# A change to a kernel

A Trainium2 kernel in raw Bass. Each change is traced through the code before it is run; then its result is given, and at the end why.

## The inputs

The reference program's inputs, by name, type and shape:

~~~text
x: float32 [3125, 256]
src: int32 [53125]
dst: int32 [53125]
L0_gnn_W: float32 [256, 256]
L0_gnn_att_src: float32 [4, 64]
L0_gnn_att_dst: float32 [4, 64]
L0_gnn_bias: float32 [256]
L0_ffn_router_w1: float32 [256, 128]
L0_ffn_router_b1: float32 [128]
L0_ffn_router_w2: float32 [128, 6]
L0_ffn_router_b2: float32 [6]
L0_ffn_expert_w1: float32 [6, 256, 256]
L0_ffn_expert_b1: float32 [6, 256]
L0_ffn_expert_w2: float32 [6, 256, 256]
L0_ffn_expert_b2: float32 [6, 256]
L0_ffn_expert_w3: float32 [6, 256, 256]
L0_ffn_expert_b3: float32 [6, 256]
~~~

## The kernel

This version passes the check below. Parts that the changes do not touch are left out, as marked.

~~~python
import concourse.bass as bass
from concourse import mybir
from collections import namedtuple
from contextlib import ExitStack
N, D, H, C = 3125, 256, 4, 64
NW, NP = 25, 125
E_IN = 53125
NT = 18
EC = 128 * NT
BLK = 8
NCOL = 416
NB_P = NCOL // BLK
# ... lines 13 to 15 left out
HC = C + 1
ROW = H * HC
K2 = D // 128
EX, RH = 6, 128
BIG = 1.0e30
EPS = 1e-5
SLOPE = 0.2
# ... lines 23 to 35 left out
NF = len(FFN)
N_FA = NF - 1
BEFORE_SPREAD, BEFORE_SUM, BEFORE_RUNS, BEFORE_MAXIMA = 2, 10, 17, NF - 2
PEX_AFTER, E2_AFTER = ("l1", 1), ("l2", 2)
Win = namedtuple("Win", "w q half")
# ... lines 41 to 44 left out
def gat_ffn(nc, x, src, dst, w_gnn, att_src, att_dst, gnn_bias, rw1, rb1, rw2, rb2,
            ew1, eb1, ew2, eb2, ew3, eb3, out):
    f32, bf16, i32, u32 = mybir.dt.float32, mybir.dt.bfloat16, mybir.dt.int32, mybir.dt.uint32
    ALU, ACT, AX = mybir.AluOpType, mybir.ActivationFunctionType, mybir.AxisListType
    ctx = ExitStack()
    with ctx:
        def sb(name, shape, dt=f32):
            return ctx.enter_context(nc.sbuf_tensor(name, shape, dt))
# ... lines 53 to 61 left out
        iota_n = sb("iota_n", [128, NP])
        wbase = sb("wbase", [128, NW + 1])
        pass_step = sb("pass_step", [1, NW])
        iota_e = sb("iota_e", [NP, 8])
# ... lines 66 to 79 left out
        X = work[0:NP, 0:NW * D].rearrange("p (t d) -> p t d", d=D)
        xw = sb("xw", [NP, 2, D])
        HS = sb("HS", [NP, NW, ROW + H])
# ... lines 83 to 88 left out
        MSG = work[:, NT * 128:NT * (128 + ROW)].rearrange("p (j r) -> p j r", r=ROW)
# ... lines 90 to 99 left out
        MAIN_T, EXTRA_T = pass_tiles("m"), pass_tiles("x")
        row_same = sb("row_same", [H, 256])
        row_pen = sb("row_pen", [H, 256])
# ... lines 103 to 108 left out
        nval = sb("nval", [NP, 2, H])
# ... lines 110 to 112 left out
        lold = sb("lold", [NP, H])
        own = sb("own", [NP, H])
        fac = sb("fac", [NP, H])
        al = sb("al", [128, NT, H])
        lr = sb("lr", [128, NT, H])
        ev = sb("ev", [128, NT, H])
        st = sb("st", [NP, ROW])
        rden = sb("rden", [NP, H])
        gat = sb("gat", [NP, D])
        terms = sb("terms", [NP, EX + 3, D])
        xn = sb("xn", [NP, 2, D])
        stats = sb("stats", [NP, NW, 6])
        mean = sb("mean", [NP, NW])
        rs = sb("rs", [NP, NW])
        rv = sb("rv", [NP, NW])
        rt = sb("rt", [NP, NW])
        mv = sb("mv", [NP, 2])
        xT = sb("xT", [128, 2, K2, NP])
        rhid = sb("rhid", [RH, NP])
        h1 = sb("h1", [128, 2, K2, NP])
# ... lines 133 to 162 stand in the diff
        unsorted = sb("unsorted", [1, 1], i32)
        g_flat = G[0:NP, :, :, :].rearrange("p q j r -> p (q j r)")
        hs_flat = HS[:, :, :].rearrange("p w r -> p (w r)")
        keys_in = o_flat[0:NP, 0:SORT_KEYS].bitcast(i32)
        keys, key_no = hs_flat[:, 0:SORT_KEYS], hs_flat[:, SORT_KEYS:2 * SORT_KEYS]
        below = g_flat[:, NT * ROW:NT * ROW + SORT_KEYS]
        edge_no, rank, threshold, n_below, rank_i = (
            g_flat[:, 8 * ROW + i * SQ:8 * ROW + (i + 1) * SQ] for i in range(5))
        rank_i = rank_i.bitcast(i32)
        move_to = sb("move_to", [NP, 1], i32)
        move = sb("move", [NP, 2], i32)
# ... lines 174 to 206 left out
        s_chain = sem("s_chain")
        s_tick = sem("s_tick")
# ... lines 209 to 224 left out
        s_out = [sem("s_out0"), sem("s_out1")]
        s_x1 = sem("s_x1")
        s_piece = sem("s_piece")
        s_fa = sem("s_fa")
        s_fd = sem("s_fd")
        s_done = sem("s_done")
        s_lgm = sem("s_lgm")
        s_pex = sem("s_pex")
        s_gap = sem("s_gap")
        s_e2 = sem("s_e2")
        s_wts = sem("s_wts")
        Sems = namedtuple("Sems", "onehot ob turned ot cand row ends back mid mids nval spread old fac zed ev den "
                                  "msg agg merged")
        def pass_sems(s):
            return Sems(*[sem(f"s_{n}_{s}") for n in Sems._fields])
        MAIN_S, EXTRA_S = pass_sems("m"), pass_sems("x")
# ... lines 241 to 243 left out
        def row(t, w):
            return t[:, bass.ds(w, 1), :].rearrange("p a d -> p (a d)")
        def most_passes(eng):
            eng.wait_ge(s_plan, 1)
            return eng.value_load(plan[0:1, 2 * NW:2 * NW + 1], min_val=1, max_val=NW)
        def is_unsorted(eng):
            eng.wait_ge(s_order, 1)
            return eng.value_load(unsorted[0:1, 0:1], min_val=0, max_val=128)
        def extras(eng, most, x, w, body):
            with eng.If(most > 1):
                n = eng.value_load(plan[0:1, bass.ds(NW + w, 1)], min_val=1, max_val=NW)
                with eng.If(n > 1):
                    with eng.Fori(1, n) as c:
                        body(eng.snap(x), c)
                        eng.reg_add(x, x, 1)
        def windows(body):
            def run(eng):
                body(Win(0, 0, 0), False, True, True)
                with eng.Fori(0, (NW - 3) // 2) as i:
                    body(Win(i * 2 + 1, 1, i), True, True, True)
                    body(Win(i * 2 + 2, 0, i + 1), True, True, True)
                body(Win(NW - 2, 1, (NW - 2) // 2), True, True, False)
                body(Win(NW - 1, 0, (NW - 1) // 2), True, False, False)
            return run
        def val(eng, v):
            return v if isinstance(v, int) else eng.to_reg(v)
        def counter(eng, name):
            x = eng.alloc_register(name)
            eng.reg_mov(x, 0)
            return x
        @block.sync
        def _(sp):
# ... lines 276 to 278 left out
            def load_steps(steps):
                for c, d in steps:
                    for a, b in HALVES:
                        sp.dma_start(X[a:b, c:d, :], xv[a:b, c:d, :]).then_inc(s_x[c // X_STEP], 16)
# ... lines 283 to 287 left out
            sp.dma_start(edges[E_IN:E_PAD, :].rearrange("(p s) k -> p (s k)", p=3),
                         pads[:, :, :].rearrange("p s k -> p (s k)")).then_inc(s_edged, 16)
# ... lines 290 to 306 left out
            for c, d in STEPS:
                sp.wait_ge(s_hs, d)
                for a, b in HALVES:
                    sp.dma_start(tv[a:b, c:d, :], HS[a:b, c:d, 0:ROW]).then_inc(s_table, 16)
# ... lines 311 to 323 left out
            def window(v, prev, nxt, nxt2):
                if nxt2:
                    gathered, seen = val(sp, 16 * NT * (v.half + 1)), val(sp, v.w + 1)
                    e0 = first_edge(v.w + 2)
                    sp.wait_ge(s_gath[v.q], gathered)
                    sp.wait_ge(MAIN_S.onehot, seen)
                    load(e0, v.q)
                def extra(n, c):
                    e0 = first_edge(v.w)
                    start = nc.s_assert_within(e0 + c * (2 * EC), 0, 2 * BLK * NB, skip_runtime_bounds_check_because=
                                               "a pass starts before the window's last edge")
                    start, main, before = offset(start), val(sp, v.w + 1), val(sp, n + 1)
                    sp.wait_ge(MAIN_S.merged, main)
                    sp.wait_ge(EXTRA_S.merged, before)
                    sp.dma_start(XEI[:, :, :].rearrange("p j k -> p (j k)"),
                                 edge_list[bass.ds(start, 2 * EC)].rearrange("(p j) -> p j", p=128))\
                        .then_inc(s_xload, 16)
                extras(sp, most, x_no, v.w, extra)
                if nxt:
                    if prev:
                        used = val(sp, v.w)
                    at = offset((v.w + 1) * (NP * D))
                    if prev:
                        sp.wait_ge(s_x1, used)
                    load_x(at, 1 - v.q)
                if prev:
                    store(v.w - 1, 1 - v.q)
            def store(w, q):
                done, at = val(sp, w + 1), offset(w * (NP * D))
                sp.wait_ge(s_done, done)
                sp.dma_start(out_list[bass.ds(at, NP * D)].rearrange("(p d) -> p d", p=NP), yo[:, q, :]).then_inc(s_out[q], 16)
            def load_x(at, q):
                sp.dma_start(xw[:, q, :], x_list[bass.ds(at, NP * D)].rearrange("(p d) -> p d", p=NP)).then_inc(s_xw[q], 16)
            load(first_edge(0), 0)
            load(first_edge(1), 1)
            load_x(0, 0)
            windows(window)(sp)
            store(NW - 1, (NW - 1) % 2)
            sp.wait_ge(s_out[0], 16 * ((NW + 1) // 2))
            sp.wait_ge(s_out[1], 16 * (NW // 2))
            sp.wait_ge(s_table, 32 * len(STEPS))
        @block.gpsimd
        def _(pool):
            pool.memset(pads[:, :, 0:1], 0).then_inc(s_const, 1)
            pool.memset(pads[:, :, 1:2], PAD_DST).then_inc(s_const, 1)
# ... lines 369 to 376 left out
            def hold():
                pool.tensor_tensor(tick[:, :], tick[:, :], tick[:, :], ALU.mult).then_inc(s_tick, 1)
                pool.wait_ge(s_tick, 1)
                pool.sem_clear(s_tick)
# ... lines 381 to 388 left out
            with pool.If(is_unsorted(pool) > 0):
# ... lines 390 to 395 left out
                with pool.Fori(0, SQ) as s:
                    pool.tensor_copy(move_to[:, :], rank_i[:, bass.ds(s, 1)]).then_inc(s_tick, 1)
                    pool.tensor_copy(move[:, :], pairs_in[:, bass.ds(s, 1), :].rearrange("p a k -> p (a k)"))\
                        .then_inc(s_tick, 1)
                    pool.wait_ge(s_tick, 2)
                    pool.sem_clear(s_tick)
# ... lines 402 to 404 left out
                    hold()
                pool.tensor_tensor(tick[:, :], tick[:, :], tick[:, :], ALU.mult).then_inc(s_sorted, 1)
            most = most_passes(pool)
            x_no = counter(pool, "x_pool")
            pool.wait_ge(s_table, 32 * len(STEPS))
            def gather(idx, q, done):
                for j in range(NT):
# ... lines 412 to 417 stand in the diff
                    pool.wait_ge(s_load[1 - v.q], loaded)
                    hold()
                    if prev:
                        pool.wait_ge(MAIN_S.msg, used)
                        hold()
                    gather(EI[:, 1 - v.q, :, :], 1 - v.q, s_gath[1 - v.q])
                def extra(n, c):
                    pool.wait_ge(s_xload, (n + 1) * 16)
                    hold()
                    gather(XEI, v.q, s_xgath)
# ... lines 428 to 436 stand in the diff
            links = [0]
            def link(ins):
# ... lines 439 to 444 stand in the diff
            def settle():
                link(v_.memset(scrap[:, :], 0.0))
                relink()
            def relink():
                dve.sem_clear(s_chain)
                links[0] = 0
            def rsqrt(r, var, v, t):
                link(v_.tensor_scalar(v, var, EPS, None, ALU.add))
                link(v_.tensor_scalar(r.bitcast(i32), v.bitcast(i32), -0.5, 1597463007.0, ALU.mult, ALU.add))
                link(v_.tensor_scalar(v, v, -0.5, None, ALU.mult))
                for _ in range(3):
# ... lines 456 to 461 stand in the diff
                link(v_.tensor_copy(parts[1], left))
                return lambda: v_.tensor_tensor(parts[2], left, parts[1], ALU.subtract)
            dve.wait_ge(s_ein, 32)
            tell(v_.tensor_copy(pairs_in[:, :, 0], src_in), s_pairs, 1)
            tell(v_.tensor_copy(pairs_in[:, :, 1], dst_in), s_pairs, 2)
            for t in (MAIN_T, EXTRA_T):
                link(v_.memset(t["same"][:, 0:1], 0.0))
                link(v_.memset(t["first"][:, 0:1], 1.0))
# ... lines 470 to 476 stand in the diff
                for a in range(2):
                    link(v_.tensor_tensor(att_tmp[:, :, :], wk[:, :, 0:C], att[:, a, :, :], ALU.mult))
                    to = wk[:, :, C:HC].rearrange("p h c -> p (h c)") if a == 0 else wx[:, k, ROW:ROW + H]
                    tell(v_.tensor_reduce(to, att_tmp[:, :, :], AX.X, ALU.add), s_wx, 2 * k + a + 1)
# ... lines 481 to 483 left out
            tell(v_.tensor_reduce(descended[:, :], descents, AX.X, ALU.max), s_descents, 1)
            dve.wait_ge(s_descsum, 1)
            tell(v_.tensor_copy(unsorted[:, :], bank(2)[0:1, 0:1]), s_order, 1)
            relink()
            with dve.If(is_unsorted(dve) > 0):
                tell(v_.memset(rank, 0.0), s_keys_used, 1)
                dve.wait_ge(s_numbers, 2)
                with dve.Fori(0, SORT_CHUNKS) as c:
# ... lines 492 to 527 left out
            for i, (c, d) in enumerate(STEPS):
                dve.wait_ge(s_x[i], 32)
                for t in range(c, d):
                    v_.bn_stats(row(stats, t), row(X, t)).then_inc(s_stats, 1)
# ... lines 532 to 544 left out
            def keep_h(t, q):
                dve.wait_ge(s_h0, t + 1)
                tell(v_.tensor_copy(row(HS, t), PS[0:NP, 2 + q, 0:ROW + H]), s_hs, t + 1)
            normalise(0, 0)
            normalise(1, 1)
            with dve.Fori(0, (NW - 2) // 4) as i:
# ... lines 551 to 557 left out
                    dve.wait_ge(s_xt0, t + 1)
                    normalise(t + 2, t % 2)
                keep_h(t, t % 2)
            most = most_passes(dve)
# ... lines 562 to 602 stand in the diff
            def runs(t, n, S):
                dve.wait_ge(S.back, n + 1)
                link(v_.tensor_copy(t["mid"][:, NT:NT + 2, :], p_back))
                parts = [t["mid_b"][:, :, s, :] for s in range(PARTS)]
                tell(split(parts, t["mid"][:, :, :], t["mid"][:, :, :])(), S.mid, n + 1)
            def maxima(w, n, first, S):
                hs = row(HS, w)
                a_dst = hs[:, ROW:ROW + H]
# ... lines 611 to 617 stand in the diff
                link(v_.scalar_tensor_tensor(nmax[:, :], cmid[:, 0:H], cnone[:, :], old, ALU.add, ALU.max))
                link(v_.tensor_tensor(cmax[:, :], nmax[:, :], a_dst, ALU.add))
                link(v_.scalar_tensor_tensor(nval[:, 1, :], cmax[:, :], SLOPE, cmax[:, :], ALU.mult, ALU.max))
# ... lines 621 to 655 stand in the diff
                if not first:
                    dve.wait_ge(S.merged, n + 2)
                    settle()
            def finish(w, q, half):
                dve.wait_ge(MAIN_S.merged, w + 1)
                s3 = st[:, :].rearrange("p (h c) -> p h c", c=HC)
                link(v_.tensor_scalar(rden[:, :], s3[:, :, C], 1e-16, None, ALU.add))
                link(v_.reciprocal(rden[:, :], rden[:, :]))
                link(v_.tensor_tensor(gat[:, :].rearrange("p (h c) -> p h c", c=C), s3[:, :, 0:C],
                                      rden[:, :].unsqueeze(2).broadcast_to([NP, H, C]), ALU.mult))
# ... lines 666 to 675 stand in the diff
            def route_logits(u):
                m = piece("logits")
                dve.wait_ge(s_piece, u * NF + m + 1)
                tell(v_.tensor_tensor(lg[:, :], bank(m)[0:NP, 0:EX], rb2_b[:, :], ALU.add), s_fd, u + 1)
                link(v_.tensor_reduce(lmx[:, :], lg[:, :], AX.X, ALU.max))
# ... lines 681 to 712 stand in the diff
                if prev:
                    route_best(w - 1)
                if nxt:
                    n = Win(w + 1, 1 - q, v.half + q)
                    dve.wait_ge(s_load[n.q], 16 * (n.half + 1))
                    edges_of(T, EI[:, n.q, :, :], O[:, n.q, :, :], n.w, n.w, S)
                if prev:
                    route_weights(w - 1)
                if nxt:
                    dve.wait_ge(s_gath[n.q], 16 * NT * (n.half + 1))
                    candidates(T, G[:, n.q, :, :], n.w, S)
                merge(w, w, True, S)
                def extra(n, c):
                    S, T = EXTRA_S, EXTRA_T
                    dve.wait_ge(s_xload, (n + 1) * 16)
                    edges_of(T, XEI, O[:, q, :, :], w, n, S)
                    dve.wait_ge(s_xgath, (n + 1) * (16 * NT))
                    candidates(T, G[:, q, :, :], n, S)
# ... lines 731 to 738 stand in the diff
                if nxt:
                    across(w + 1, S)
                finish(w, q, v.half)
                dve.wait_ge(s_x1, w + 1)
                if nxt:
# ... lines 744 to 754 stand in the diff
            dve.wait_ge(s_gath[0], 16 * NT)
            candidates(MAIN_T, G[:, 0, :, :], 0, MAIN_S)
            across(0, MAIN_S)
            runs(MAIN_T, 0, MAIN_S)
            maxima(0, 0, True, MAIN_S)
            body = window
            body(Win(0, 0, 0), False, True, True)
            body(Win(1, 1, 0), True, True, True)
            body(Win(2, 0, 1), True, True, True)
            with dve.Fori(1, (NW - 3) // 2) as i:
                body(Win(i * 2 + 1, 1, i), True, True, True)
                body(Win(i * 2 + 2, 0, i + 1), True, True, True)
            body(Win(NW - 2, 1, (NW - 2) // 2), True, True, False)
            body(Win(NW - 1, 0, (NW - 1) // 2), True, False, False)
# ... lines 769 to 775 stand in the diff
                return nc.scalar.activation(o, i, ACT.Copy)
            for k in range(K2):
                act.dma_start(wx[:, k, 0:ROW].rearrange("p (h c) -> p h c", c=HC)[:, :, 0:C],
                              w_gnn[128 * k:128 * k + 128, :].rearrange("p (h c) -> p h c", c=C))\
                    .then_inc(s_wg, 16)
            for a, v in enumerate((att_src, att_dst)):
                act.dma_start(att[:, a, :, :].rearrange("p h c -> p (h c)"),
                              v.rearrange("h c -> (h c)").partition_broadcast(128)).then_inc(s_wg, 16)
            act.dma_start(brows[0:2 * EX, :], eb1.rearrange("e (k p) -> (e k) p", p=128)).then_inc(s_wb, 16)
            act.dma_start(brows[2 * EX:4 * EX, :], eb2.rearrange("e (k p) -> (e k) p", p=128))\
                .then_inc(s_wb, 16)
            act.dma_start(brows[4 * EX:4 * EX + 1, :], rb1.unsqueeze(0)).then_inc(s_wb, 16)
# ... lines 788 to 798 left out
            copy(bcols[:, :], bank(0)[:, 0:4 * EX + 1]).then_inc(s_bc, 1)
# ... lines 800 to 809 left out
            def narrow(q, n, S):
                act.wait_ge(S.onehot, n + 1)
# ... lines 812 to 817 left out
            def factor(n, S):
                act.wait_ge(S.old, n + 1)
                nc.scalar.activation(fac[:, :], lold[:, :], ACT.Exp).then_inc(S.fac, 1)
            def exponentials(n, S):
                act.wait_ge(S.zed, n + 1)
                nc.scalar.activation(ev[:, :, :], lr[:, :, :], ACT.Exp).then_inc(S.ev, 1)
                act.wait_ge(S.ev, n + 1)
                copy(MSG[:, :, :].rearrange("p j (h c) -> p j h c", c=HC)[:, :, :, C],
                     ev[:, :, :]).then_inc(S.den, 1)
            def take(u, m):
                kind, e = FFN[m]
                act.wait_ge(s_piece, u * NF + m + 1)
                if kind == "turn":
                    ins = copy(xT[:, 0, :, :].rearrange("p k n -> p (k n)"), bank(m)[:, 0:K2 * NP])
                elif kind == "hidden":
                    ins = nc.scalar.activation(rhid[:, :], bank(m)[:, 0:NP], ACT.Relu,
                                               bias=bcols[:, 4 * EX:4 * EX + 1])
# ... lines 835 to 840 stand in the diff
                                               scale=wa[:, e:e + 1])
                else:
                    for f in range(K2):
                        to = h1[:, e % 2, f, :] if kind == "l1" else h2[:, e, f, :]
                        col = (2 * EX if kind == "l2" else 0) + 2 * e + f
                        ins = nc.scalar.activation(to, bank(m)[:, f * NP:(f + 1) * NP], ACT.Relu,
                                                   bias=bcols[:, col:col + 1])
                ins.then_inc(s_fa, 1)
            def takes(u, a, b):
                for m in range(a, b):
                    if FFN[m][0] != "logits":
# ... lines 852 to 858 stand in the diff
            def window(v, prev, nxt, nxt2):
                w = v.w
                if prev:
                    takes(w - 1, 0, BEFORE_SPREAD)
                exponentials(w, MAIN_S)
                factor(w, MAIN_S)
                if prev:
                    takes(w - 1, BEFORE_SPREAD, BEFORE_SUM)
                def extra(n, c):
                    narrow(v.q, n, EXTRA_S)
                    transposed(n, EXTRA_S)
                    exponentials(n, EXTRA_S)
                    factor(n, EXTRA_S)
                extras(act, most, x_no, w, extra)
                if nxt:
                    narrow(1 - v.q, w + 1, MAIN_S)
                    transposed(w + 1, MAIN_S)
                if prev:
                    takes(w - 1, BEFORE_SUM, NF)
# ... lines 878 to 882 left out
        def _(pe):
# ... lines 884 to 937 left out
            def to_row(t, n, S):
                pe.wait_ge(S.cand, n + 1)
                for k in range(2):
                    for v in range(2):
                        last = nc.tensor.transpose(p_row[:, v, k:256:2], t["cand"][:, k, v, :], ident[:, :])
                last.then_inc(S.row, 1)
# ... lines 944 to 949 left out
            def maxima(t, n, S):
                pe.wait_ge(S.mid, n + 1)
# ... lines 952 to 956 left out
            def spread(n, S):
                pe.wait_ge(S.nval, n + 1)
# ... lines 959 to 963 left out
            def aggregate(q, n, S):
                pe.wait_ge(S.msg, n + 1)
# ... lines 966 to 969 left out
            def pieces(u, a, b, first=False):
                for m in range(a, b):
# ... lines 972 to 974 left out
                    elif m >= 3:
                        pe.wait_ge(s_fa, u * N_FA + taken(m - 3))
                    elif m == 0 and not first:
                        pe.wait_ge(s_fa, u * N_FA)
                    ps = bank(m)
                    def ready(kind2, e2=0):
                        pe.wait_ge(s_fa, u * N_FA + taken(piece(kind2, e2)))
# ... lines 982 to 1000 left out
                    elif kind == "turn_w":
                        pe.wait_ge(s_wts, u + 1)
# ... lines 1003 to 1013 left out
            def window(v, prev, nxt, nxt2):
                w, q = v.w, v.q
                first = isinstance(w, int) and w == 1
                if prev:
                    pieces(w - 1, 0, BEFORE_SPREAD, first)
                spread(w, MAIN_S)
                if prev:
                    pieces(w - 1, BEFORE_SPREAD, BEFORE_SUM)
                aggregate(q, w, MAIN_S)
                def extra(n, c):
                    to_row(EXTRA_T, n, EXTRA_S)
                    transposed(n, EXTRA_S)
                    from_row(n, EXTRA_S)
                    maxima(EXTRA_T, n, EXTRA_S)
                    spread(n, EXTRA_S)
                    aggregate(q, n, EXTRA_S)
                extras(pe, most, x_no, w, extra)
                if nxt:
                    to_row(MAIN_T, w + 1, MAIN_S)
                    transposed(w + 1, MAIN_S)
                if prev:
                    pieces(w - 1, BEFORE_SUM, BEFORE_RUNS)
                if nxt:
                    from_row(w + 1, MAIN_S)
                if prev:
                    pieces(w - 1, BEFORE_RUNS, BEFORE_MAXIMA)
                if nxt:
                    maxima(MAIN_T, w + 1, MAIN_S)
                if prev:
                    pieces(w - 1, BEFORE_MAXIMA, NF)
            to_row(MAIN_T, 0, MAIN_S)
            transposed(0, MAIN_S)
            from_row(0, MAIN_S)
            maxima(MAIN_T, 0, MAIN_S)
            window(Win(0, 0, 0), False, True, True)
            window(Win(1, 1, 0), True, True, True)
            window(Win(2, 0, 1), True, True, True)
            with pe.Fori(1, (NW - 3) // 2) as i:
                window(Win(i * 2 + 1, 1, i), True, True, True)
                window(Win(i * 2 + 2, 0, i + 1), True, True, True)
            window(Win(NW - 2, 1, (NW - 2) // 2), True, True, False)
            window(Win(NW - 1, 0, (NW - 1) // 2), True, False, False)
            pieces(NW - 1, 0, NF)
_INS = ["x", "src", "dst", "L0_gnn_W", "L0_gnn_att_src", "L0_gnn_att_dst", "L0_gnn_bias", "L0_ffn_router_w1",
        "L0_ffn_router_b1", "L0_ffn_router_w2", "L0_ffn_router_b2", "L0_ffn_expert_w1", "L0_ffn_expert_b1",
        "L0_ffn_expert_w2", "L0_ffn_expert_b2", "L0_ffn_expert_w3", "L0_ffn_expert_b3"]
def kernel(**inputs):
    import numpy as _np
    import concourse.bacc as _bacc
# ... lines 1063 to 1070 left out
    args.append(nc.dram_tensor("out_0_dram", (N, D), _mybir.dt.float32, kind="ExternalOutput").ap())
# ... lines 1072 to 1074 left out
~~~

## The check

Each version is built for the chip and then run in the instruction-level simulator with its race detector on. The run must end, and the outputs must be finite and agree with the reference within bounds. A version can fail by a data race, a semaphore race, a deadlock, NaN or inf, wrong values, a read of memory that it has not written, or a refusal by the build. The simulator fills memory that was never written with NaN and refuses most reads of bytes that still belong to an earlier tile.

## Change 1, to the kernel above

~~~diff
--- before.py
+++ after.py
@@ -133,30 +133,31 @@
         h2 = sb("h2", [128, EX, K2, NP])
         lg = sb("lg", [NP, EX])
         lmx = sb("lmx", [NP, 1])
-        pex = sb("pex", [NP, EX])
+        pex = sb("pex", [NP, 8])
         psm = sb("psm", [NP, 1])
-        prob = sb("prob", [NP, 8])
         top = sb("top", [NP, 8])
         topi = sb("topi", [NP, 8], u32)
         topf = sb("topf", [NP, 2])
         gap = sb("gap", [NP, 1])
         e2 = sb("e2", [NP, 1])
-        pw = sb("pw", [NP, 2])
+        pw = sb("pw", [NP, 1])
         wa = sb("wa", [NP, 8])
         wb = sb("wb", [NP, 8])
         wT = sb("wT", [8, NP])
+        partial = sb("partial", [NP, 4, D])
         yo = sb("yo", [NP, 2, D])
         pairs_in = G[0:NP, 0, 0:4, :].rearrange("p a b -> p (a b)")[:, 0:2 * SQ].bitcast(i32).rearrange(
             "p (s k) -> p s k", k=2)
         src_in = G[0:NP, 1, 0:4, :].rearrange("p a b -> p (a b)")[:, 0:SQ].bitcast(i32)
         dst_in = G[0:NP, 1, 0:4, :].rearrange("p a b -> p (a b)")[:, SQ:2 * SQ].bitcast(i32)
         n_pad = E_PAD - E_IN
-        pads = sb("pads", [3, n_pad // 3, 2], i32)
         pairs = G[:, 0, 4:8, :].rearrange("p a b -> p (a b)")[:, 0:2 * NCOL].bitcast(i32).rearrange(
             "p (s k) -> p s k", k=2)
         o_flat = O[:, :, :, :].rearrange("p q j n -> p (q j n)")
         below_w = o_flat[:, 0:2 * NW * NB_P].rearrange("p (k w b) -> p k w b", k=2, b=NB_P)
         pass_of = o_flat[0:1, 0:NW * NW].rearrange("p (w c) -> p w c", c=NW)
+        pads = o_flat[0:3, 2 * NW * NB_P:2 * NW * NB_P + 2 * (n_pad // 3)].bitcast(i32).rearrange(
+            "p (s k) -> p s k", k=2)
         next_pair = sb("next_pair", [128, 2], i32)
         descents = o_flat[:, 0:NCOL]
         descended = sb("descended", [128, 1])
@@ -412,6 +413,22 @@
                     pool.indirect_dma_start(
                         G[:, q, j, :], None, table,
                         bass.IndirectOffsetOnAxis(ap=idx[:, j, 0:1], axis=0)).then_inc(done, 16)
+            def combine(u, q, half):
+                terms_in, kept = val(pool, (u + 1) * N_FA), half
+                if not (isinstance(half, int) and half == 0):
+                    kept = val(pool, half * 16)
+                    pool.wait_ge(s_out[q], kept)
+                    hold()
+                pool.wait_ge(s_fa, terms_in)
+                hold()
+                four = partial[:, :, :]
+                for n, (o, a, b) in enumerate((
+                        (four, terms[:, q:q + 4, :], terms[:, q + 4:q + 8, :]),
+                        (four[:, 0:2, :], four[:, 0:2, :], four[:, 2:4, :]))):
+                    pool.tensor_tensor(o, a, b, ALU.add).then_inc(s_tick, 1)
+                    pool.wait_ge(s_tick, n + 1)
+                pool.sem_clear(s_tick)
+                pool.tensor_tensor(yo[:, q, :], four[:, 0, :], four[:, 1, :], ALU.add).then_inc(s_done, 1)
             def window(v, prev, nxt, nxt2):
                 if nxt:
                     loaded, used = val(pool, 16 * (v.half + v.q + 1)), val(pool, v.w)
@@ -428,9 +445,21 @@
                     pool.wait_ge(EXTRA_S.msg, n + 1)
                     hold()
                 extras(pool, most, x_no, v.w, extra)
+                if not isinstance(v.w, int) or v.w >= 2:
+                    combine(v.w - 2, v.q, v.half - 1)
             pool.wait_ge(s_load[0], 16)
             gather(EI[:, 0, :, :], 0, s_gath[0])
-            windows(window)(pool)
+            window(Win(0, 0, 0), False, True, True)
+            window(Win(1, 1, 0), True, True, True)
+            window(Win(2, 0, 1), True, True, True)
+            window(Win(3, 1, 1), True, True, True)
+            window(Win(4, 0, 2), True, True, True)
+            with pool.Fori(2, (NW - 3) // 2) as i:
+                window(Win(i * 2 + 1, 1, i), True, True, True)
+                window(Win(i * 2 + 2, 0, i + 1), True, True, True)
+            window(Win(NW - 2, 1, (NW - 2) // 2), True, True, False)
+            window(Win(NW - 1, 0, (NW - 1) // 2), True, False, False)
+            combine(NW - 2, 1, (NW - 2) // 2)
         @block.vector
         def _(dve):
             v_ = nc.vector
@@ -439,6 +468,9 @@
                 links[0] += 1
                 ins.then_inc(s_chain, 1)
                 dve.wait_ge(s_chain, links[0])
+            def note(ins):
+                links[0] += 1
+                ins.then_inc(s_chain, 1)
             def tell(ins, done, n):
                 ins.then_inc(done, 1)
                 dve.wait_ge(done, n)
@@ -456,6 +488,13 @@
                     link(v_.tensor_tensor(t, r, r, ALU.mult))
                     link(v_.tensor_tensor(t, t, v, ALU.mult))
                     link(v_.scalar_tensor_tensor(r, t, 1.5, r, ALU.add, ALU.mult))
+            def rsqrt_column(r, var, v, t):
+                link(v_.tensor_scalar(v, var, EPS, None, ALU.add))
+                link(v_.tensor_scalar(r.bitcast(i32), v.bitcast(i32), -0.5, 1597463007.0, ALU.mult, ALU.add))
+                link(v_.tensor_scalar(v, v, -0.5, None, ALU.mult))
+                for _ in range(3):
+                    link(v_.scalar_tensor_tensor(t, r, r, v, ALU.mult, ALU.mult))
+                    link(v_.scalar_tensor_tensor(r, t, 1.5, r, ALU.add, ALU.mult))
             def split(parts, t, left):
                 link(v_.tensor_copy(parts[0], t))
                 link(v_.tensor_tensor(left, t, parts[0], ALU.subtract))
@@ -470,7 +509,7 @@
                 link(v_.memset(t["inside"][:, NT - 1:NT], 0.0))
             link(v_.memset(row_same[:, 0:1], 0.0))
             link(v_.memset(row_end[:, 255:256], 1.0))
-            tell(v_.memset(prob[:, EX:8], -1.0), EXTRA_S.merged, 1)
+            tell(v_.memset(pex[:, EX:8], -1.0), EXTRA_S.merged, 1)
             dve.wait_ge(s_wg, 64)
             for k in range(K2):
                 wk = wx[:, k, 0:ROW].rearrange("p (h c) -> p h c", c=HC)
@@ -562,41 +601,41 @@
             x_no = counter(dve, "x_dve")
             def edges_of(t, ei, o, w, n, S):
                 link(v_.tensor_scalar(t["dstf"][:, :], ei[:, :, 1], wbase[:, bass.ds(w, 1)], None, ALU.subtract))
-                tell(v_.tensor_tensor(o, iota_n[:, :].unsqueeze(1).broadcast_to([128, NT, NP]),
+                v_.tensor_tensor(o, iota_n[:, :].unsqueeze(1).broadcast_to([128, NT, NP]),
                                  t["dstf"][:, :].unsqueeze(2).broadcast_to([128, NT, NP]),
-                                 ALU.is_equal), S.onehot, n + 1)
+                                 ALU.is_equal).then_inc(S.onehot, 1)
+                note(v_.tensor_copy(t["cand"][:, :, 1, :],
+                                    t["dstf"][:, 0:NT:NT - 1].unsqueeze(2).broadcast_to([128, 2, H])))
                 link(v_.tensor_tensor(t["same"][:, 1:NT], t["dstf"][:, 1:NT], t["dstf"][:, 0:NT - 1],
                                       ALU.is_equal))
-                link(v_.tensor_scalar(t["pen"][:, :, :], t["same"][:, :].unsqueeze(1).broadcast_to([128, H, NT]),
+                note(v_.tensor_scalar(t["pen"][:, :, :], t["same"][:, :].unsqueeze(1).broadcast_to([128, H, NT]),
                                  -1.0, BIG, ALU.add, ALU.mult))
                 link(v_.tensor_tensor_scan(t["first"][:, 1:NT], t["same"][:, 1:NT], t["same"][:, 1:NT], 1.0,
                                            ALU.mult, ALU.mult))
+                note(v_.tensor_scalar(t["fa"][:, :, :],
+                                      t["first"][:, :].unsqueeze(1).broadcast_to([128, H, NT]),
+                                      -1.0, BIG, ALU.add, ALU.mult))
                 link(v_.tensor_scalar(t["inside"][:, 0:NT - 1], t["first"][:, 0:NT - 1], -1.0, None, ALU.add))
                 link(v_.scalar_tensor_tensor(t["inside"][:, 0:NT - 1], t["same"][:, 1:NT], -1.0,
                                              t["inside"][:, 0:NT - 1], ALU.add, ALU.mult))
             def candidates(t, g, n, S):
                 gv = g.rearrange("p j (h c) -> p h j c", c=HC)[:, :, :, C]
+                note(v_.tensor_copy(t["mid"][:, 0:NT, H], t["inside"][:, :]))
                 link(v_.tensor_copy(t["a"][:, :, :], gv))
                 flat = "p h j -> p (h j)"
+                note(v_.tensor_tensor(t["fa"][:, :, :], t["fa"][:, :, :], t["a"][:, :, :], ALU.add))
                 link(v_.tensor_tensor_scan(t["run"][:, :, :].rearrange(flat), t["pen"][:, :, :].rearrange(flat),
                                            t["a"][:, :, :].rearrange(flat), -BIG, ALU.add, ALU.max))
-                link(v_.tensor_scalar(t["fa"][:, :, :],
-                                      t["first"][:, :].unsqueeze(1).broadcast_to([128, H, NT]),
-                                      -1.0, BIG, ALU.add, ALU.mult))
-                link(v_.tensor_tensor(t["fa"][:, :, :], t["fa"][:, :, :], t["a"][:, :, :], ALU.add))
                 link(v_.tensor_copy(t["cand"][:, 1, 0, :], t["run"][:, :, NT - 1]))
-                link(v_.tensor_copy(t["cand"][:, :, 1, :],
-                                    t["dstf"][:, 0:NT:NT - 1].unsqueeze(2).broadcast_to([128, 2, H])))
-                tell(v_.tensor_reduce(t["cand"][:, 0, 0, :], t["fa"][:, :, :], AX.X, ALU.max), S.cand, n + 1)
+                v_.tensor_reduce(t["cand"][:, 0, 0, :], t["fa"][:, :, :], AX.X, ALU.max).then_inc(S.cand, 1)
                 link(v_.tensor_tensor(t["mid"][:, 0:NT, 0:H], t["run"][:, :, :].rearrange("p h j -> p j h"),
                                  t["inside"][:, :].unsqueeze(2).broadcast_to([128, NT, H]), ALU.mult))
-                link(v_.tensor_copy(t["mid"][:, 0:NT, H], t["inside"][:, :]))
             def across(n, S):
                 dve.wait_ge(S.row, n + 1)
                 values, nodes = p_row[:, 0, :], p_row[:, 1, :]
                 link(v_.tensor_copy(row_run[:, :], nodes))
                 link(v_.tensor_tensor(row_same[:, 1:256], row_run[:, 1:256], row_run[:, 0:255], ALU.is_equal))
-                link(v_.tensor_scalar(row_pen[:, :], row_same[:, :], -1.0, BIG, ALU.add, ALU.mult))
+                note(v_.tensor_scalar(row_pen[:, :], row_same[:, :], -1.0, BIG, ALU.add, ALU.mult))
                 link(v_.tensor_scalar(row_end[:, 0:255], row_same[:, 1:256], -1.0, 1.0, ALU.mult, ALU.add))
                 link(v_.tensor_tensor_scan(row_run[:, :], row_pen[:, :], values, -BIG, ALU.add, ALU.max))
                 tell(v_.tensor_tensor(row_run[:, :], row_run[:, :], row_end[:, :], ALU.mult), S.ends, n + 1)
@@ -611,7 +650,7 @@
                 old = hs[:, 0:ROW].rearrange("p (h c) -> p h c", c=HC)[:, :, C] if first else nmax[:, :]
                 if not first:
                     link(v_.tensor_copy(lold[:, :], nval[:, 1, :]))
-                link(v_.tensor_copy(nval[:, 0, :], a_dst))
+                note(v_.tensor_copy(nval[:, 0, :], a_dst))
                 dve.wait_ge(S.mids, n + 1)
                 link(v_.tensor_reduce(cmid[:, :], p_mid.rearrange("p (s c) -> p c s", s=PARTS), AX.X, ALU.add))
                 link(v_.tensor_scalar(cnone[:, :], cmid[:, H:H + 1], -1.0, BIG, ALU.add, ALU.mult))
@@ -621,35 +660,36 @@
                 lo = split([nval_b[:, s, :, :] for s in range(PARTS)], nval[:, :, :], nv[:, :, :])
                 relink()
                 lo().then_inc(S.nval, 1)
-            def rescale(w, n, first, S):
+            def exponents(t, w, n, first, S):
+                hs = row(HS, w)
+                a_src = hs[:, 0:ROW].rearrange("p (h c) -> p h c", c=HC)[:, :, C]
                 if first:
-                    hs = row(HS, w)
-                    a_src = hs[:, 0:ROW].rearrange("p (h c) -> p h c", c=HC)[:, :, C]
                     link(v_.tensor_tensor(own[:, :], a_src, hs[:, ROW:ROW + H], ALU.add))
-                    link(v_.scalar_tensor_tensor(lold[:, :], own[:, :], SLOPE, own[:, :], ALU.mult, ALU.max))
-                tell(v_.tensor_tensor(lold[:, :], lold[:, :], nval[:, 1, :], ALU.subtract), S.old, n + 1)
-            def exponents(t, n, S):
+                    note(v_.scalar_tensor_tensor(lold[:, :], own[:, :], SLOPE, own[:, :], ALU.mult, ALU.max))
                 dve.wait_ge(S.spread, n + 1)
                 link(v_.tensor_reduce(spd[:, :, :, :].rearrange("p j k h -> p j (k h)"),
                                       p_spread.rearrange("p j s c -> p j c s"), AX.X, ALU.add))
+                v_.tensor_tensor(lold[:, :], lold[:, :], nval[:, 1, :], ALU.subtract).then_inc(S.old, 1)
                 link(v_.tensor_tensor(al[:, :, :], t["a"][:, :, :].rearrange("p h j -> p j h"),
                                       spd[:, :, 0, :], ALU.add))
                 link(v_.scalar_tensor_tensor(lr[:, :, :], al[:, :, :], SLOPE, al[:, :, :], ALU.mult, ALU.max))
                 link(v_.tensor_tensor(lr[:, :, :], lr[:, :, :], spd[:, :, 1, :], ALU.subtract))
-                tell(v_.tensor_scalar(lr[:, :, :], lr[:, :, :], 0.0, None, ALU.min), S.zed, n + 1)
+                v_.tensor_scalar(lr[:, :, :], lr[:, :, :], 0.0, None, ALU.min).then_inc(S.zed, 1)
             def messages(g, n, S):
                 dve.wait_ge(S.ev, n + 1)
-                tell(v_.tensor_tensor(MSG[:, :, :].rearrange("p j (h c) -> p (j h) c", c=HC)[:, :, 0:C],
+                v_.tensor_tensor(MSG[:, :, :].rearrange("p j (h c) -> p (j h) c", c=HC)[:, :, 0:C],
                                  g.rearrange("p j (h c) -> p (j h) c", c=HC)[:, :, 0:C],
                                  ev[:, :, :].rearrange("p j h -> p (j h)").unsqueeze(2)
-                                 .broadcast_to([128, NT * H, C]), ALU.mult), S.msg, n + 1)
+                                 .broadcast_to([128, NT * H, C]), ALU.mult).then_inc(S.msg, 1)
             def merge(w, n, first, S):
                 dve.wait_ge(S.fac, n + 1)
                 s3 = st[:, :].rearrange("p (h c) -> p h c", c=HC)
                 old = row(HS, w)[:, 0:ROW].rearrange("p (h c) -> p h c", c=HC) if first else s3
-                link(v_.tensor_tensor(s3, old, fac[:, :].unsqueeze(2).broadcast_to([NP, H, HC]), ALU.mult))
+                n_c = C if first else HC
                 if first:
-                    link(v_.tensor_copy(s3[:, :, C], fac[:, :]))
+                    note(v_.tensor_copy(s3[:, :, C], fac[:, :]))
+                link(v_.tensor_tensor(s3[:, :, 0:n_c], old[:, :, 0:n_c],
+                                      fac[:, :].unsqueeze(2).broadcast_to([NP, H, n_c]), ALU.mult))
                 relink()
                 dve.wait_ge(S.agg, n + 1)
                 v_.tensor_tensor(st[:, :], st[:, :], p_sum, ALU.add).then_inc(S.merged, 1)
@@ -666,10 +706,12 @@
                 link(v_.tensor_tensor(gat[:, :], gat[:, :], gbias[:, :], ALU.add))
                 dve.wait_ge(s_xw[q], 16 * (half + 1))
                 x1 = terms[:, q * (EX + 2), :]
+                if not (isinstance(w, int) and w < 2):
+                    dve.wait_ge(s_done, w - 1)
                 link(v_.scalar_tensor_tensor(x1, gat[:, :], 0.0, xw[:, q, :], ALU.max, ALU.add))
                 link(v_.bn_stats(stats[:, 0, :], x1))
                 link(v_.bn_aggr(mv[:, :], stats[:, 0, :]))
-                rsqrt(rs[:, 0:1], mv[:, 1:2], rv[:, 0:1], rt[:, 0:1])
+                rsqrt_column(rs[:, 0:1], mv[:, 1:2], rv[:, 0:1], rt[:, 0:1])
                 relink()
                 v_.tensor_scalar(xn[:, 0, :], x1, mv[:, 0:1], rs[:, 0:1],
                                  ALU.subtract, ALU.mult).then_inc(s_x1, 1)
@@ -681,32 +723,32 @@
                 tell(v_.tensor_scalar(lg[:, :], lg[:, :], lmx[:, :], None, ALU.subtract), s_lgm, u + 1)
             def route_best(u):
                 dve.wait_ge(s_pex, u + 1)
-                link(v_.tensor_reduce(psm[:, :], pex[:, :], AX.X, ALU.add))
-                link(v_.reciprocal(psm[:, :], psm[:, :]))
-                link(v_.tensor_scalar(prob[:, 0:EX], pex[:, :], psm[:, :], None, ALU.mult))
-                link(v_.max(top[:, :], prob[:, :]))
-                link(v_.max_index(topi[:, :], top[:, :], prob[:, :]))
-                tell(v_.tensor_tensor(gap[:, :], top[:, 1:2], top[:, 0:1], ALU.subtract), s_gap, u + 1)
-                link(v_.tensor_copy(topf[:, :], topi[:, 0:2]))
+                note(v_.tensor_reduce(psm[:, :], pex[:, 0:EX], AX.X, ALU.add))
+                link(v_.max(top[:, :], pex[:, :]))
+                note(v_.reciprocal(psm[:, :], psm[:, :]))
+                note(v_.max_index(topi[:, :], top[:, :], pex[:, :]))
+                link(v_.tensor_tensor(gap[:, :], top[:, 1:2], top[:, 0:1], ALU.subtract))
+                note(v_.tensor_copy(topf[:, :], topi[:, 0:2]))
+                v_.tensor_tensor(gap[:, :], gap[:, :], psm[:, :], ALU.mult).then_inc(s_gap, 1)
             def route_weights(u):
+                link(v_.tensor_scalar(wb[:, :], iota_e[:, :], topf[:, 0:1], None, ALU.is_equal))
                 dve.wait_ge(s_e2, u + 1)
-                link(v_.tensor_scalar(pw[:, 0:1], e2[:, :], 1.0, None, ALU.add))
-                link(v_.reciprocal(pw[:, 0:1], pw[:, 0:1]))
-                link(v_.tensor_tensor(pw[:, 1:2], e2[:, :], pw[:, 0:1], ALU.mult))
-                link(v_.tensor_scalar(wa[:, :], iota_e[:, :], topf[:, 0:1], pw[:, 0:1], ALU.is_equal, ALU.mult))
-                link(v_.tensor_scalar(wb[:, :], iota_e[:, :], topf[:, 1:2], pw[:, 1:2], ALU.is_equal, ALU.mult))
-                tell(v_.tensor_tensor(wa[:, :], wa[:, :], wb[:, :], ALU.add), s_wts, u + 1)
-            def combine(u, q, half):
-                dve.wait_ge(s_fa, (u + 1) * N_FA)
-                if half is not None:
-                    dve.wait_ge(s_out[q], 16 * half)
+                note(v_.tensor_scalar(pw[:, :], e2[:, :], 1.0, None, ALU.add))
+                link(v_.tensor_scalar(wa[:, :], iota_e[:, :], topf[:, 1:2], e2[:, :], ALU.is_equal, ALU.mult))
+                note(v_.reciprocal(pw[:, :], pw[:, :]))
+                link(v_.tensor_tensor(wa[:, :], wa[:, :], wb[:, :], ALU.add))
+                tell(v_.tensor_scalar(wa[:, :], wa[:, :], pw[:, :], None, ALU.mult), s_wts, u + 1)
+            def combine_last():
+                u, q = NW - 1, (NW - 1) % 2
+                dve.wait_ge(s_fa, NW * N_FA)
+                dve.wait_ge(s_done, NW - 1)
+                dve.wait_ge(s_out[q], 16 * (u // 2))
                 v_.tensor_reduce(yo[:, q, :], terms[:, q:q + EX + 2, :].rearrange("p s d -> p d s"), AX.X,
                                  ALU.add).then_inc(s_done, 1)
             def window(v, prev, nxt, nxt2):
                 w, q = v.w, v.q
                 S, T = MAIN_S, MAIN_T
-                exponents(T, w, S)
-                rescale(w, w, True, S)
+                exponents(T, w, w, True, S)
                 if prev:
                     route_logits(w - 1)
                 messages(G[:, q, :, :], w, S)
@@ -731,8 +773,7 @@
                     across(n, S)
                     runs(T, n, S)
                     maxima(w, n, False, S)
-                    exponents(T, n, S)
-                    rescale(w, n, False, S)
+                    exponents(T, w, n, False, S)
                     messages(G[:, q, :, :], n, S)
                     merge(w, n, False, S)
                 extras(dve, most, x_no, w, extra)
@@ -744,11 +785,6 @@
                     runs(T, w + 1, S)
                 if nxt:
                     maxima(w + 1, w + 1, True, S)
-                if prev:
-                    first_use = isinstance(v.half, int) and (w - 1) < 2
-                    combine(w - 1, 1 - q, None if first_use else prev_half(v))
-            def prev_half(v):
-                return v.half if v.q else v.half - 1
             dve.wait_ge(s_wb, 16 * 7)
             dve.wait_ge(s_load[0], 16)
             edges_of(MAIN_T, EI[:, 0, :, :], O[:, 0, :, :], 0, 0, MAIN_S)
@@ -769,7 +805,7 @@
             route_logits(NW - 1)
             route_best(NW - 1)
             route_weights(NW - 1)
-            combine(NW - 1, (NW - 1) % 2, (NW - 1) // 2)
+            combine_last()
         @block.scalar
         def _(act):
             def copy(o, i):
@@ -835,6 +871,8 @@
                 elif kind == "turn_w":
                     ins = copy(wT[:, :], bank(m)[0:8, 0:NP])
                 elif kind == "bias3":
+                    if not (isinstance(u, int) and u == 0):
+                        act.wait_ge(s_done, u)
                     ins = copy(terms[:, 1, :], bank(m)[0:NP, 0:D])
                 elif kind == "l3":
                     ins = nc.scalar.activation(terms[:, 2 + e, :], bank(m)[0:NP, 0:D], ACT.Copy,
@@ -852,7 +890,7 @@
                         take(u, m)
                     if FFN[m] == PEX_AFTER:
                         act.wait_ge(s_lgm, u + 1)
-                        nc.scalar.activation(pex[:, :], lg[:, :], ACT.Exp).then_inc(s_pex, 1)
+                        nc.scalar.activation(pex[:, 0:EX], lg[:, :], ACT.Exp).then_inc(s_pex, 1)
                     if FFN[m] == E2_AFTER:
                         act.wait_ge(s_gap, u + 1)
                         nc.scalar.activation(e2[:, :], gap[:, :], ACT.Exp).then_inc(s_e2, 1)
~~~

### Trace

**Step 1. Hunks in order.**
- `pex` widens to [NP,8], `prob` goes, `pw` shrinks, `partial` [NP,4,D] is new, and `pads` becomes a view of `o_flat`.
- Pool gains `combine` (reads `terms`, writes `partial`, `yo`; uses `s_out`, `s_fa`, `s_tick`, `s_done`), and its windows are peeled to 4.
- DVE gains `note` (increments `s_chain`, no wait) and `rsqrt_column`. The -1 memset moves to `pex`.
- `edges_of`, `candidates`, `across`, `maxima`: several `link`/`tell` become `note` or a bare increment; `cand`, `fa`, `mid` writes move.
- `rescale` folds into `exponents`; `messages` loses its wait; `merge` splits its columns.
- `finish` waits `s_done`; `route_best` and `route_weights` are rewritten; `combine` leaves DVE, and `combine_last` remains.
- ACT: `bias3` waits `s_done`; exp writes `pex[:, 0:EX]`.

**Step 2. Space and `pads`.** `partial` adds 4096 bytes per partition; the total cannot be formed from the printed lines. `pads` starts at element 2*25*52 = 2600 of 2*18*125 = 4500, behind `below_w`. `descents` (416) and `pass_of` (625) lie below it. `E_PAD` and `SORT_KEYS` are left out, so an overlap with `keys_in` cannot be decided.

**Step 3. Is `note` sound as a count?** Each `note` adds one to `links[0]`; the next `link` waits for the total, so it covers every earlier note. A clear with a note pending would be the danger. In `merge`, the `note` of `s3[:, :, C]` is followed by `link(...s3[:, :, 0:n_c]...)`, then `relink()`. In `maxima` the `nval` note precedes the `cmid` link. No clear overtakes an increment. A reader placed between a note and the next link is not covered, however, so each reader must be checked.

**Step 4. `edges_of`, `candidates`.** `dstf` is linked before its readers, and `same` before `pen` and the scan. The `fa` note reads linked `first`; two links follow it. In `candidates`, `a` is linked, then `fa` is noted, then the `run` scan is linked, and the `cand` reduction reads `fa` after that. `mid[:, :, H]` is rewritten after `runs` waited `S.mid`. The `cand` overwrite in `edges_of` follows `across`, which waits `S.row` raised by the transposes that read it. `O` goes to readers through `S.onehot`.

**Step 5. `across`, `exponents`, `messages`, `merge`.** `row_pen` is noted and `row_end` linked before the scan. `lold` is noted, then the `spd` link covers it, then the subtraction raises `S.old`. The `lr` minimum follows a linked subtraction. `ev` and `MSG` are reused only after `S.agg`, which PE raises after `S.msg`. In `merge` the 64 columns and column C are disjoint, as is right for `first`; otherwise `n_c` is 65. For an extra pass, `st` is ordered because sp waits `MAIN_S.merged` before the load.

**Step 6. Pool `combine`, values.** For q=0 it sums terms 0..3 with 4..7; for q=1, 1..4 with 5..8. `x1` sits at slot 0 or 8, bias at 1, experts at 2..7: eight terms each way. First trips: w=2 runs combine(0), w=3 combine(1), w=4 combine(2) with `s_out[0]` at 16. The loop i=2..10 covers 5..22, then 23, 24, and finally combine(23, 1, 11) needs 176, the eleven odd stores 1..21. `partial` reuse: combine(u) waits `s_fa`, whose bias3 for u waited `s_done` ≥ u, which is the previous reader's increment. `finish(w)` waits `s_done` ≥ w-1, so combine(w-2), the last reader of that slot, is done.

**Step 7. Does the later combine close a cycle?** sp window w ends with `store(w - 1...)`, waiting `s_done` ≥ w. That comes from pool window w+1, after its gather and its `extras`. The gather of w+2 needs loads issued in sp window w before the store, so that part is free. With an extra pass in window w+1, pool would wait `s_xload`, which sp issues only in window w+1, behind the store: a deadlock. It needs a window with more than one pass. The mean is 53125/25 = 2125 edges against EC = 2304, so an evenly spread graph would rarely trigger it; the input is not printed.

**Step 8. Waits lost with DVE's `combine`.** It waited for all ACT takes each window. `wa` is rewritten by `route_weights(u)`; its ACT readers of u-1 finish before PE's m=0 piece (`s_fa` ≥ u*N_FA), which leads to the `logits` piece that DVE waits on through `s_piece`. The order survives.

**Step 9. `route_best`.** The `psm` note and `top` link come first; reciprocal and `max_index` are notes; the `gap` link covers both. Scaling by `psm` after the top-two difference gives the same gap. `pex[:, 6:8]` holds -1, below any exponential. Then come `note(v_.tensor_copy(topf[:, :], topi[:, 0:2]))` and an unlinked multiply into `gap`. `topf` is left pending.

**Step 10. Who waits before `topf` is read?** `route_weights` now opens with `link(v_.tensor_scalar(wb[:, :], iota_e[:, :], topf[:, 0:1], None, ALU.is_equal))`, ahead of `dve.wait_ge(s_e2, u + 1)`. In a middle window, say w=10, `if nxt:` places `edges_of` between the two calls, and its first `link` counts the `topf` note. In window 24, `nxt` is False: `route_best(23)` runs straight into `route_weights(23)`. The stream is copy to `topf`, multiply into `gap`, read of `topf`, with no wait. The tail repeats it with `route_best(NW - 1)` and `route_weights(NW - 1)`. The old code linked `topf` and read it after `s_e2`.

**Step 11. Does engine order close it?** The Trainium skill's VectorE page says the pipeline drain does not make a same-engine read-after-write safe. It also reports that one intervening DVE op removed the stale read on silicon, so the values may well be right. That is a measured outcome, not a wait, and no semaphore orders these two accesses. `s_gap` is raised by the multiply, not by the copy, and nothing waits on it here either.

**Step 12. Rest.** `wa` is linked before the add; the `pw` reciprocal is covered by that link and used after it. `combine_last` waits for `s_done` ≥ 24 before writing.

**Step 13. Weighing.** The `topf` read is unordered on every input, in two places, and a race detector should report it. The sp/pool cycle would be met earlier but only with an extra pass, so it ranks second. The forecast is a data race on `topf`, with the doubt that the detector may accept same-engine order at that distance.

Verdict before the run: it fails with a data race (chance of passing: 24 in 100).

### Result

The version failed with a data race.

~~~text
RaceCondition: Single-core race (core 0)
READ(topf) without proper synchronization with prior op WRITE(topf) which is DVE instruction #2141, but this READ is only synchronized with DVE instructions through #2140.
Prior Instruction I-4440 : DVE TensorCopy wait:S[s_chain]>=12 out=[dt.float32@topf_set:[[2, 125], [1, 2]]] in=[dt.uint32@topi_set:[[8, 125], [1, 2]]]  update:S[s_chain]++1
Current Instruction I-4442 : DVE TensorScalarPtr out=[dt.float32@wb_set:[[8, 125], [1, 8]]] in=[dt.float32@iota_e_set:[[8, 125], [1, 8]], dt.float32@topf_set:[[2, 125], [1, 1]]] op0=AluOpType.is_equal reverse0=False op1=AluOpType.bypass reverse1=False apply_transpose=False is_tensor_scalar_addr=False is_scalar_tensor_tensor=False is_tensor_tensor_scan=False negate_second_output=False  update:S[s_chain]++1
~~~

## Trying a fix

Step 10 found this fault. I-4440 is the noted copy to `topf`, DVE instruction #2141; I-4442 reads `topf` for `wb`, ordered only through #2140. A repair can count the copy before both end calls; linking it in `route_best` serves each caller.

~~~diff
--- before.py
+++ after.py
@@ -729,5 +729,5 @@
                 note(v_.max_index(topi[:, :], top[:, :], pex[:, :]))
                 link(v_.tensor_tensor(gap[:, :], top[:, 1:2], top[:, 0:1], ALU.subtract))
-                note(v_.tensor_copy(topf[:, :], topi[:, 0:2]))
+                link(v_.tensor_copy(topf[:, :], topi[:, 0:2]))
                 v_.tensor_tensor(gap[:, :], gap[:, :], psm[:, :], ALU.mult).then_inc(s_gap, 1)
             def route_weights(u):
~~~

The wait now follows the copy, so `wb` reads a finished `topf` in window 24 and in the tail alike. The count is unchanged, since `note` and `link` both add one, and no new dependency on another engine arises. The other pending notes are covered by a link before their readers. What remains is the cycle of step 7, between `s_done` and `s_xload`, should a checked graph need an extra pass; that is the chief doubt. Chance of passing: 77 in 100.

The patched version passed the check.

The run confirms that a wait between the copy and both reads of `topf` ends the reported race, and that step 7's cycle did not stop the checked runs; the patched version was not run on a chip. The patch cures the fault. It gives up one `note`: the multiply into `gap`, which raises `s_gap`, is now issued only after the copy has completed. A linked copy placed after that multiply would leave `s_gap` free of the copy.

## Why change 1 failed

A read needs a wait that covers the completion of the write before it, or an explicit drain, even on one engine; the message applies this rule to the pair. Before the change the copy to `topf` was itself a `link`, so its completion was awaited whatever came next, a skipped `edges_of` included.

The Trainium skill's VectorE page puts a same-engine read-after-write under the same need, yet the multiply that stands between the two is the kind of op it measured as enough. Harm on a chip is therefore unclear.

The trace in hindsight. The forecast of the trace was right. Step 10 decided it, naming the exact stream of `topf` copy, `gap` multiply and `wb` read.

One slip: step 12 says "the `pw` reciprocal is covered by that link", after naming the link on `wa` before the add. The reciprocal is issued after that link; the link on the `wa` add covers it.

The result settles the doubt in step 13 whether the detector accepts engine order at that distance: it does not. Step 7's cycle still stands in the patched version, whose pass neither proves nor refutes it for a graph with an extra pass. By the printed lines `combine(w - 1, ...)` needs nothing from the extra pass of window w+1, so running it ahead of `extras` in Pool's window would likely break the cycle. Step 2 rested on left-out declarations, and step 7's "rarely" on a guess about the input.

To carry over. When waits on a same-engine chain are replaced by bare increments, follow each pending write to its next reader along every branch, above all the last iteration, where the block whose wait covers it in the other iterations is skipped.
